# A change to a kernel

A Trainium2 kernel in Tile. Each change is traced through the code before it is run; then its result is given, and at the end why.

## The inputs

From the reference program:

~~~python
kernel_name = 'mk_metaformer_d2_conv_nchw256_4e8ece'
~~~

The reference program's inputs, by name, type and shape:

~~~text
x: float32 [2, 256, 64, 64]
L0_conv_w_qk: float32 [512, 256]
L0_conv_qk_g: float32 [512]
L0_conv_qk_b: float32 [512]
L0_conv_qk_m: float32 [512]
L0_conv_qk_v: float32 [512]
L0_conv_w_v: float32 [256, 256]
L0_conv_v_g: float32 [256]
L0_conv_v_b: float32 [256]
L0_conv_v_m: float32 [256]
L0_conv_v_v: float32 [256]
L0_conv_w_pe: float32 [256, 1, 5, 5]
L0_conv_pe_g: float32 [256]
L0_conv_pe_b: float32 [256]
L0_conv_pe_m: float32 [256]
L0_conv_pe_v: float32 [256]
L0_conv_w_proj: float32 [256, 256]
L0_conv_pr_g: float32 [256]
L0_conv_pr_b: float32 [256]
L0_conv_pr_m: float32 [256]
L0_conv_pr_v: float32 [256]
L0_ffn_U_i: float32 [256, 256]
L0_ffn_V_i: float32 [256, 256]
L0_ffn_b_i: float32 [256]
L0_ffn_U_f: float32 [256, 256]
L0_ffn_V_f: float32 [256, 256]
L0_ffn_b_f: float32 [256]
L0_ffn_U_c: float32 [256, 256]
L0_ffn_V_c: float32 [256, 256]
L0_ffn_b_c: float32 [256]
L0_ffn_U_o: float32 [256, 256]
L0_ffn_V_o: float32 [256, 256]
L0_ffn_b_o: float32 [256]
L1_conv_w_hw: float32 [32, 1, 3, 3]
L1_conv_b_hw: float32 [32]
L1_conv_w_w: float32 [32, 1, 1, 11]
L1_conv_b_w: float32 [32]
L1_conv_w_h: float32 [32, 1, 11, 1]
L1_conv_b_h: float32 [32]
L1_conv_ln_g: float32 [32]
L1_conv_ln_b: float32 [32]
L1_conv_in_proj_w: float32 [128, 32]
L1_conv_conv1d_w: float32 [64, 1, 4]
L1_conv_conv1d_b: float32 [64]
L1_conv_x_proj_w: float32 [34, 64]
L1_conv_dt_proj_w: float32 [64, 2]
L1_conv_dt_proj_b: float32 [64]
L1_conv_A_log: float32 [64, 16]
L1_conv_D: float32 [64]
L1_conv_out_proj_w: float32 [32, 64]
L1_ffn_gate_w: float32 [256, 8]
L1_ffn_gate_b: float32 [8]
L1_ffn_W1: float32 [8, 256, 512]
L1_ffn_b1: float32 [8, 512]
L1_ffn_W2: float32 [8, 512, 256]
L1_ffn_b2: float32 [8, 256]
~~~

## The kernel

This version passes the check below. Parts that the changes do not touch are left out, as marked.

~~~python
from contextlib import ExitStack
import numpy as np
import concourse.bass as bass
import concourse.tile as tile
from concourse import mybir
from concourse.bass import ds
from concourse.masks import make_identity
F32 = mybir.dt.float32
BF16 = mybir.dt.bfloat16
I32 = mybir.dt.int32
AF = mybir.ActivationFunctionType
ALU = mybir.AluOpType
AX = mybir.AxisListType
PSUM = bass.MemoryType.PSUM
P = 128
B, C, HH, WW = 2, 256, 64, 64
N = HH * WW
HEADS, HD, AREA = 8, 32, 4
NA = N // AREA
AROWS = HH // AREA
CH = 64
STEPS = N // CH
WARM = 14
# ... lines 24 to 26 left out
E, HID = 8, 512
TB, RB = 512, 256
# ... lines 29 to 38 left out
def window(d, size, lo=0, hi=None):
    hi = size if hi is None else hi
    return max(0, -(lo + d)), min(size, hi - lo - d)
class Shared:
    def __init__(self, tc, ctx, ap):
        nc = tc.nc
        cp = ctx.enter_context(tc.tile_pool(name="shared", bufs=1))
# ... lines 46 to 58 left out
        at = COL[name].start + i
# ... lines 60 to 70 left out
def area_attention(tc, sh, ap):
    nc, x = tc.nc, sh.x
    NM, NQ, GH = NA // P, NA // 512, HEADS // 2
    AREAS = [(b, a) for b in range(B) for a in range(AREA)]
    FULL, HALVES = slice(0, NA), [slice(512 * h, 512 * h + 512) for h in range(NQ)]
    with ExitStack() as ctx:
        cp = ctx.enter_context(tc.tile_pool(name="a_const", bufs=1))
        p1 = ctx.enter_context(tc.tile_pool(name="a_1", bufs=1))
# ... lines 79 to 81 left out
        ps2 = ctx.enter_context(tc.tile_pool(name="a_psum_2", bufs=1, space=PSUM))
        ctx.enter_context(tc.manual_schedule())
        for i, (b, a) in enumerate(AREAS):
# ... lines 85 to 88 left out
        for name in ("wq", "wk", "wv", "wpr"):
# ... lines 90 to 92 left out
        ones = cp.tile([P, HD], F32, name="ones")
        nc.gpsimd.memset(ones, 1.0)
# ... lines 95 to 98 left out
        held, xns, vhs, vts, qs, ks, kds, mxs, accs, ys, nms = ({} for _ in range(11))
        GROUPS = [(A, c) for A in range(len(AREAS)) for c in range(2)]
        HM = NM // NQ
# ... lines 102 to 107 left out
        def wide():
            return ps1.tile([P, 2, 512], F32, name="ps", tag="ps")
        def bank():
            return ps2.tile([P, 512], F32, name="po", tag="po")
        def temp(name, A):
            if (name, A) not in held:
                if early[0] is not None and A == 0:
# ... lines 115 to 118 left out
        def columns_of(half, part):
            return HALVES[half] if part is None else slice(512 * half + 256 * part, 512 * half + 256 * part + 256)
# ... lines 121 to 125 left out
        def area(A):
            b, a = AREAS[A]
            return x[:, :, b, a * NA : (a + 1) * NA]
        def average(src, to, half, more=None):
            ps = bank()
            for c in range(len(src)):
                nc.tensor.matmul(
                    ps, sh.mean_w, src[c][:, HALVES[half]], start=c == 0, stop=c == len(src) - 1
                )
            if more is None:
                nc.scalar.copy(to[:, HALVES[half]], ps)
            else:
                nc.scalar.activation(to[:, HALVES[half]], ps, AF.Identity, bias=more)
        def mean(A, half):
            average([area(A)[:, c] for c in range(2)], temp("pm", A), half)
        def mean_sum(A):
            mark(nc.vector.tensor_tensor(temp("pm", A), area(A)[:, 0], area(A)[:, 1], ALU.add))
# ... lines 143 to 148 left out
        def centre(A, c, at=FULL):
            if A not in xns:
                xns[A] = p1.tile([P, 2, NA], F32, name="xn")
            mark(nc.vector.tensor_tensor(xns[A][:, c, at], area(A)[:, c, at], temp("pm", A)[:, at], ALU.subtract))
        def square(A, c, at=FULL):
# ... lines 154 to 156 left out
        def root(A, part, at=FULL):
            n = (at.stop - at.start) // 32
            if part == 0:
# ... lines 160 to 163 left out
            elif part == 3:
                y = held.pop(("root", at.start))
# ... lines 166 to 169 left out
            else:
                cut = slice((part - 1) * n // 2, part * n // 2)
                y, t = held["root", at.start][:, cut], held["turned", at.start][:, cut]
                nc.gpsimd.tensor_tensor(y, t, minus_half.to_broadcast([P, n // 2]), ALU.pow)
        def scale(A, c, at=FULL):
# ... lines 175 to 177 left out
        def v_half(A, c, half):
            if A not in vhs:
                vhs[A] = p2.tile([P, 2, AROWS + 4, WW], F32, name="vh")
            ps, r0 = bank(), 2 + half * AROWS // NQ
            project(w["wv"], c, columns(xns[A]), HALVES[half], ps)
# ... lines 183 to 189 left out
        def v_tokens(A, c, half):
            blocks = bank().rearrange("p (m d) -> p m d", d=P)
            src = vhs[A][:, c, 2 : 2 + AROWS].rearrange("p r w -> p (r w)")
            if half == 0:
                vts[A, c] = p2.tile([P, NM, P], F32, name="vt")
# ... lines 195 to 198 left out
        def rows_of(wt, G, half, s, t, out, ps, part):
            A, c = GROUPS[G]
            ps = bank() if ps is None else ps
            at = columns_of(half, part)
# ... lines 203 to 205 left out
        def query(G, half, part=None, ps=None):
            if not part:
                if half == 0:
                    nms[G] = p2.tile([P, NQ, GH, NM], F32, name="nm")
                qs[G, half] = p2.tile([P, 512], F32, name=f"q{half}")
            rows_of(w["wq"], G, half, s_qk, t_qk, qs[G, half], ps, part)
        def key(G, half, ps=None):
# ... lines 213 to 220 left out
        CHUNKS += [(i, n) for i in range(HM, NM) for n in range(NQ)]
        def maxima(G, at):
            i, n = CHUNKS[at] if G == 0 else divmod(at, 2)
            keys = ks[G, n] if G == 0 else ks[G, 0] if n else kds[G]
            tiles, made = [wide(), wide()], []
            for h in range(GH):
                made.append(nc.tensor.matmul(
# ... lines 228 to 239 left out
            else:
                for h in range(GH):
# ... lines 242 to 246 left out
            return made[1].ins
        def join(G, half, eng=nc.gpsimd):
            nm = nms[G][:, :, :, HM * half : HM * half + HM]
            rest = p1.tile([P, GH, HM], F32, name="rest")
            parts = held["parts"] = p1.tile([P, GH, 3, HM], BF16, name="parts")
            least = nm[:, 0]
            if G == 0:
                nc.vector.tensor_tensor(rest, nm[:, 0], nm[:, 1], ALU.min)
                least = rest
            for i in range(2):
                eng.tensor_copy(parts[:, :, i], least)
                eng.tensor_tensor(rest if i == 0 else parts[:, :, 2], least, parts[:, :, i], ALU.subtract)
                least = rest
        def place(G, half):
            n = GH * 3 * HM
            ps = bank()[:n, :P]
            nc.tensor.matmul(
                ps, held.pop("parts").rearrange("p h k i -> p (h k i)"), ident_b, start=True, stop=True
            )
            rows = p1.tile([n, P], BF16, name="rows")
            nc.scalar.copy(rows, ps)
            mxs[G, half] = p1.tile([P, 512], BF16, name=f"mx{half}")
            for h in range(GH):
                nc.sync.dma_start(
                    mxs[G, half][HD * h : HD * h + 3].rearrange("k (i n) -> k i n", n=P),
                    rows[3 * HM * h : 3 * HM * (h + 1)],
                )
        def taps(A):
            vh, a = vhs[A], AREAS[A][1]
            for lower in range(2):
                for c in range(2):
# ... lines 278 to 283 left out
                    for k in range(25):
# ... lines 285 to 289 left out
                        part = accs[A, c][:, r0:r1, w0:w1]
                        mark(nc.vector.scalar_tensor_tensor(
                            part, vh[:, c, 2 + r0 + dy : 2 + r1 + dy, w0 + dx : w1 + dx],
                            w_pe[:, c, k : k + 1], part, ALU.mult, ALU.add,
                        ))
                        yield
# ... lines 296 to 304 stand in the diff
            to = area(A)[:, co]
            nc.scalar.activation(to, to, AF.Identity, bias=t_pr[:, co : co + 1])
        def scores(G, n, m):
            tiles, k = [wide(), wide()], ks[G, m // HM]
            for h in range(GH):
                at = slice(HD * h, HD * h + 3)
# ... lines 311 to 314 left out
            for h in range(GH):
# ... lines 316 to 319 left out
            exs = []
            for i in range(2):
                exs.append(pe.tile([P, 2, 512], F32, name=f"{'ex' if m % 4 else 'sx'}{i}", bufs=2))
                nc.scalar.activation(exs[i], tiles[i], AF.Exp, scale=HD**-0.5)
            return exs
        values_of = [None]
        def on_columns(to, h, lhs, exs, first, last):
            nc.tensor.matmul(
                to[head(h)], lhs, exs[h // 2][:, h % 2], start=first, stop=last, tile_position=(0, HD * h)
            )
        def values(G, n, m, exs):
            A, c = GROUPS[G]
            if m == 0:
                values_of[0] = ps2.tile([P, 512], F32, name="av_o")
            for h in range(GH):
                on_columns(values_of[0], h, vts[A, c][:, m, head(h)], exs, m == 0, m == NM - 1)
            if m == NM - 1:
# ... lines 337 to 346 stand in the diff
            nc.vector.reciprocal(small, turned.rearrange("p (k i) -> p k i", i=32)[:, :, 0])
            nc.vector.transpose(
                total.rearrange("p (k i) -> p k i", i=32), small.unsqueeze(2).to_broadcast([P, 512 // 32, 32])
            )
            mark(nc.vector.tensor_tensor(y, y, total, ALU.mult))
        with ExitStack() as own:
# ... lines 353 to 359 left out
            s_pr, t_pr = fold("pr", 2)
# ... lines 361 to 377 left out
            first, second = (norm(at, half) for half, at in enumerate(HALVES))
            next(first)
            next(first)
# ... lines 381 to 383 left out
            for _ in first:
                pass
            query(0, 0, None, wide()[:, 0])
            key(0, 0, wide()[:, 0])
# ... lines 388 to 394 left out
            for _ in second:
# ... lines 396 to 398 left out
            key(0, 1, wide()[:, 0])
# ... lines 400 to 409 left out
            place(0, 0)
# ... lines 411 to 417 left out
        BEFORE = {2: [(0, place, 1)], 14: [(1, place, 0)]}
        BEFORE_AREA = [{4: [(1, square_sum)], 10: [(1, scale, 1)]}, {}]
        BEHIND = [
# ... lines 421 to 426 left out
        BEHIND_AREA = [
            {
                0: [(1, mean_of_sum, 1)], 1: [(-1, shift, 0)], 3: [(0, v_tokens, 0, 1)],
                4: [(1, variance_of_sum, 0)], 5: [(1, variance_of_sum, 1), (-1, shift, 1)], 6: [(0, v_tokens, 1, 0)],
                7: [(-1, output, 0, 0)], 8: [(-1, output, 1, 0, 0)], 9: [(-1, output, 0, 1)],
                12: [(-1, output, 1, 0, 1)], 14: [(0, v_tokens, 1, 1)],
            },
            {
                1: [(1, v_half, 0, 0)], 3: [(1, v_half, 1, 0), (2, mean_sum)], 5: [(-1, output, 1, 1)],
# ... lines 436 to 439 left out
        LATE = {11: [(1, join, 0)], 15: [(2, key_difference), (1, join, 1)]}
        LATE_AREA = [
            {
                1: [(1, centre, 0), (1, centre, 1)], 2: [(1, square, 0)], 3: [(1, square, 1)],
                4: [(-1, add_taps, 1)], 5: [(1, root, 0)], 6: [(1, root, 1)], 7: [(1, root, 2)],
                9: [(1, root, 3), (1, scale, 0)],
            },
            {15: [(0, add_taps, 0)]},
        ]
        BEFORE_FIRST = {0: [(1, query, 1)], 5: [(0, place, 1)], 14: [(1, place, 0)]}
        BEHIND_FIRST = {**BEHIND[0], 0: [(1, key, 1)], 1: []}
        BEHIND_AREA_FIRST = {**BEHIND_AREA[0], 0: []}
        LATE_FIRST = {0: [(1, key_difference)], 3: [(0, join, 1)], **LATE}
        AHEAD = {t: [(1, t)] for t in range(16)}
        order = [(0, 8 + i) for i in range(8)] + [(1, i) for i in range(16)]
        AHEAD_FIRST = dict(AHEAD)
        for t in range(16):
            AHEAD_FIRST[t] = [order.pop(0) for _ in range(2 if t < 8 else 1)]
        TAPS = [
# ... lines 459 to 464 stand in the diff
        ]
        def works(G, t, *tables):
            A, c = GROUPS[G]
            mine, around = tables
            plan = [(f, G + k, a, len(GROUPS)) for k, f, *a in mine.get(t, ())]
            plan += [(f, A + k, a, len(AREAS)) for k, f, *a in around.get(t, ())]
            for f, at, a, end in plan:
                if 0 <= at < end:
                    f(at, *a)
        at_end = mybir.DependencyInfo(mybir.DependencyClass.Sync, mybir.DependencyReason.DATA)
        pending, due, total = None, {}, None
        conv = iter(())
        for g in range(16 * len(GROUPS)):
            G, t = divmod(g, 16)
            A, c = GROUPS[G]
            n, m = divmod(t, NM)
# ... lines 481 to 493 stand in the diff
                if G + k < len(GROUPS):
                    mm = maxima(G + k, at)
            if m == 0:
# ... lines 497 to 543 stand in the diff
    nc.vector.tensor_scalar(f, v, eps, None, ALU.add)
    nc.vector.tensor_scalar(a, f, -0.5, None, ALU.mult)
    nc.vector.tensor_scalar(i, f.bitcast(I32), 1, None, ALU.logical_shift_right)
    nc.vector.tensor_copy(f, i)
    nc.vector.tensor_scalar(f, f, -1.0, float(0x5F3759DF), ALU.mult, ALU.add)
    nc.vector.tensor_copy(i, f)
    y = i.bitcast(F32)
    yield y
    for _ in range(3):
# ... lines 553 to 557 left out
def three_parts(nc, pool, rest, name):
# ... lines 559 to 561 left out
    part = pool.tile(shape, BF16, name=f"{name}_part")
    for i in range(3):
        nc.vector.tensor_copy(part, rest)
        nc.vector.tensor_copy(parts[32 * i : 32 * i + 1], part[32 * i : 32 * i + 1])
        if i < 2:
            nc.vector.tensor_tensor(rest, rest, part, ALU.subtract)
    return parts
def recurrence(tc, sh, ap, mx, chunks):
    nc, x, tok = tc.nc, sh.x, sh.tok
    xn, xrows = mx.xn, mx.xrows
    M, K = B * CH, 4
    AFTER, EARLY = STEPS - 16, 4
    with ExitStack() as ctx:
        cp = ctx.enter_context(tc.tile_pool(name="r_const", bufs=1))
# ... lines 576 to 582 left out
        def halve():
            for k in range(2):
                for c in range(2):
                    nc.vector.tensor_scalar(v[:, k, c], v[:, k, c], 0.5, None, ALU.mult)
# ... lines 587 to 595 left out
        def normalise(tag, steps, again):
            with ExitStack() as own:
# ... lines 598 to 635 left out
                ready, last = measure(raw.pop(0)), None
                for g, j in enumerate(steps):
                    if g + 2 < len(steps):
                        raw[g + 2] = turn(steps[g + 2])
                    now, ready = ready, measure(raw.pop(g + 1)) if g + 1 < len(steps) else None
                    back = scale(*now)
                    if last is not None:
                        nc.scalar.copy(*last)
                    last = xs[:, :, j : j + K].rearrange("p c k m -> p c (k m)"), back.rearrange("p c k m -> p c (k m)")
                nc.scalar.copy(*last)
# ... lines 646 to 649 left out
        def run(pool, ps, m, xin, h, hc, houts, beside=None, ahead=None, kept=None, onward=None):
            late = len(houts) - (WARM if kept is not None else 0)
            def begin(j):
                banks = [ps.tile([P, 4, P], F32, name=f"z{c}") for c in range(2)]
                z = [[t[:, g, :m] for g in range(3)] for t in banks]
                if j >= late:
                    apart = beside.bank()
                    held = kept(j - late).rearrange("p c (g m) -> p c g m", g=3)
                    for c in range(2):
                        z[c][1] = apart[:, c, :m]
# ... lines 660 to 662 left out
                    nc.tensor.matmul(
                        apart[:, :, :m], sh.ident, held[:, :, 1], start=True, stop=False, skip_group_check=True
# ... lines 665 to 674 left out
            def gates(now, c, t=None, some=tuple(reversed(GATES))):
                t = pool.tile([P, 3, m], F32, name=f"t{c}") if t is None else t
                for g in some:
# ... lines 678 to 681 left out
            def next_cell(t, c):
                cell = pool.tile([P, m], F32, name=f"cell{c}")
                nc.vector.scalar_tensor_tensor(cell, t[:, 0], 1.0, t[:, 2], ALU.add, ALU.mult)
                if hc is not None:
# ... lines 686 to 694 left out
            def shift(a):
                return a.rearrange("p (b s) -> p b s", b=B)[:, :, : CH - 1]
            z, banks = begin(0)
            for j, out in enumerate(houts):
# ... lines 699 to 703 left out
                for c, g, k in order if h is not None else ():
# ... lines 705 to 708 left out
                turned = beside.turn(j - 1) if beside is not None and j else None
                if ahead is not None and ahead.main:
# ... lines 711 to 713 left out
                if ahead is not None and not ahead.main:
# ... lines 715 to 726 left out
                else:
                    parts = []
                    for c in range(2):
# ... lines 730 to 733 left out
                        if onward is None or j + 1 < len(houts):
                            two_states(out[:, c], hc_new[:, c], *parts[c])
                        else:
                            two_states(*(a[:, c, :, 1:] for a in onward[0]), *(shift(a) for a in parts[c]))
                    if onward is not None and j + 1 == len(houts):
                        for c in range(2):
                            two_states(*(a[:, c] for a in onward[1]), *parts[c])
                if turned is not None:
                    beside.add(j - 1, turned)
                    beside.tick(j > 56, j >= late)
                if ahead is not None:
                    ahead.after(j, here, banks)
                h, hc = out, hc_new
            if beside is not None:
                beside.add(len(houts) - 1, beside.turn(len(houts) - 1))
            return h, hc
        class Ahead:
            def __init__(self, xp, ps):
# ... lines 752 to 756 left out
                self.main, self.kept = False, {}
            def bank(self):
                return self.ps.tile([P, 2, C], F32, name="two", tag="two")
            def head(self, made):
                self.made = made
                self.pairs = [*range(STEPS - WARM, STEPS, 2), *range(AFTER, STEPS - WARM, 2)]
                dummy = made.tile([P, 1], F32, name="dummy")
                self.minus_half = made.tile([P, 1], F32, name="minus_half")
                nc.gpsimd.memset(self.minus_half, -0.5)
                nc.scalar.activation(dummy, sh.eps5, AF.Sqrt)
                self.take(0)
                self.measure(0)
                self.take(1)
                for i, eng, to in ((0, nc.vector, self.raw(-1)), (1, nc.gpsimd, self.raw(1))):
                    at = self.steps(i)
                    inv, less = self.inv[:, at], self.less[:, at]
                    if i == 1:
                        self.measure(1)
                    nc.scalar.activation(inv, self.mv[:, at, 1], AF.Sqrt, bias=sh.eps5)
                    nc.vector.reciprocal(inv, inv)
                    nc.vector.scalar_tensor_tensor(less, self.mv[:, at, 0], -1.0, inv, ALU.mult, ALU.mult)
                    self.head_scale(eng, i, to)
# ... lines 779 to 785 stand in the diff
                self.pool_root(self.steps(i))
                self.head_scale(nc.gpsimd, i, self.raw(i))
            def pool_root(self, at):
                inv, less = self.inv[:, at], self.less[:, at]
                nc.gpsimd.tensor_scalar(inv, self.mv[:, at, 1], 1e-5, None, ALU.add)
                nc.gpsimd.tensor_tensor(inv, inv, self.minus_half.to_broadcast([P, at.stop - at.start]), ALU.pow)
# ... lines 792 to 795 left out
            def take(self, i):
                self.turn_head(i)
                self.keep_head(i)
            def turn_head(self, i):
                self.taken = self.bank()
# ... lines 801 to 816 left out
            def head_back(self, i, xt):
                two = self.bank().rearrange("p a (b m) -> p a b m", b=2)
# ... lines 819 to 821 left out
            def back(self, j):
                if self.main:
# ... lines 824 to 829 left out
                for j0 in range(4 * (j - 1), 4 * j, 2) if 0 < j <= AFTER // 4 else ():
                    two = self.bank()
# ... lines 832 to 836 left out
            def turn_back(self, q):
                two = self.bank().rearrange("p c k -> p (c k)")[:, :C].rearrange("p (c m) -> p c m", c=2)
                back_step(two, self.xt.pop(q))
                self.back_at = q, two
            def keep_u(self, i, z):
                held = xs[:, 1, 4 + 6 * (i % 4) : 10 + 6 * (i % 4)].rearrange("p a m -> p (a m)")
                held = held.rearrange("p (c n) -> p c n", c=2)
                for c in range(2):
                    nc.scalar.copy(held[:, c], z[c][:, 0:3].rearrange("p g m -> p (g m)"))
                nc.sync.dma_start(mx.u_rows[i], held)
            def fetch_u(self, i):
                held = xs[:, :, 3 * i : 3 * i + 3].rearrange("p c a m -> p c (a m)")
# ... lines 849 to 854 stand in the diff
                    self.keep_u(j + 1, z)
                if self.main and 30 <= j < 30 + WARM:
                    self.fetch_u(j - 30)
                if not self.main and j + 2 < len(self.pairs):
                    self.keep_head(j + 2)
                    self.measure(j + 2)
                    self.head_root(j + 2)
                if not self.main:
                    self.measure_turned()
                if not self.main and j + 1 < len(self.pairs):
                    self.head_back(j + 1, self.raw(j + 1))
                if not self.main and j == 7:
                    mx.prepare(self.made, self.bank()[:, 0, : B * DI])
                if self.main and EARLY <= j + 2 < AFTER or not self.main and j >= WARM - EARLY:
                    q, two = self.back_at
                    nc.scalar.copy(xs[:, :, q], two)
                if self.main:
# ... lines 872 to 903 left out
        class Beside:
# ... lines 905 to 907 left out
            def bank(self):
                return self.ps.tile([P, 2, C], F32, name="two", tag="two")
            def turn(self, j):
                turned = self.bank()[:, 0]
# ... lines 912 to 914 left out
            def add(self, j, turned):
# ... lines 916 to 921 left out
                if j + 1 in self.ends:
                    by_pool = self.minus_half is not None and STEPS - WARM <= j < STEPS - 1
                    self.roots.append((self.pool_root if by_pool else self.root)(self.start, j + 1, self.mv))
                    self.start = j + 1
            def pool_root(self, j0, j1, mv):
                n, part = j1 - j0, slice(j0, j1)
# ... lines 928 to 930 left out
                nc.gpsimd.tensor_tensor(mx.less[:, part], mv[:, :n, 0], inv[:, :n], ALU.mult)
                nc.gpsimd.tensor_scalar(mx.less[:, part], mx.less[:, part], -1.0, None, ALU.mult)
                nc.gpsimd.tensor_scalar(mx.more[:, part], inv[:, :n], 1.0, None, ALU.add)
                self.norms += [(j0 + i, inv[:, i : i + 1]) for i in range(n)]
                yield
            def root(self, j0, j1, mv):
                n, part = j1 - j0, slice(j0, j1)
# ... lines 938 to 940 left out
                else:
                    y = self.pool.tile([P, n], F32, name="last")
# ... lines 943 to 946 left out
                nc.vector.scalar_tensor_tensor(mx.less[:, part], mv[:, :n, 0], -1.0, y, ALU.mult, ALU.mult)
                nc.vector.tensor_scalar(mx.more[:, part], y, 1.0, None, ALU.add)
                self.norms += [(j0 + i, inv[:, i : i + 1]) for i in range(n)]
                yield
            def norm(self):
                w, inv = self.norms.pop(0)
# ... lines 953 to 956 left out
            def add_norm(self, by_pool=False):
                w = self.left.pop(0)
# ... lines 959 to 963 left out
            def half_stats(self):
                while self.rest_of:
                    w = self.rest_of.pop(0)
                    nc.vector.bn_stats(mx.half[:, w, 0], tok[:, w, :P])
            def step(self):
                if self.roots and next(self.roots[0], self) is self:
                    self.roots.pop(0)
            def tick(self, fast=False, by_pool=False):
                if self.left:
                    self.add_norm(by_pool)
                for _ in range(1 + fast):
# ... lines 975 to 985 left out
        if chunks:
            made = ctx.enter_context(tc.tile_pool(name="r_made", bufs=1))
            mx.begin()
            sp = ctx.enter_context(tc.tile_pool(name="r_step", bufs=2))
# ... lines 990 to 993 left out
            first = cp.tile([P, 2, 2, M], F32, name="first")
            nc.gpsimd.memset(first, 0.0)
            ahead.head(made)
            guess, one = mx.guess, mx.one
            nc.gpsimd.memset(one, 1.0)
            tail = [xs[:, :, j] for j in range(STEPS - WARM, STEPS)]
            outs = [lambda: sp.tile([P, 2, M], F32, name="hw")] * WARM
            ways = (
                [first[:, i].rearrange("p c (b s) -> p c b s", b=B) for i in range(2)],
                [guess[:, i] for i in range(2)],
            )
            run(sp, ps, M, tail, None, None, outs, None, ahead, None, ways)
            ahead.main = True
# ... lines 1007 to 1010 left out
            h, hc = run(sp, ps, M, steps, first[:, 0], first[:, 1], steps, beside, ahead, ahead.kept.get)
            beside.rest()
            for i, t in enumerate((h, hc)):
                nc.vector.tensor_tensor(guess[:, i], guess[:, i], t, ALU.subtract)
            for b in range(B):
                last = slice(CH * (b + 1) - 1, CH * (b + 1))
                nc.gpsimd.memset(guess[:, :, :, last], 0.0)
            return beside.left
        mx.begin()
        with ExitStack() as own:
            made = own.enter_context(tc.tile_pool(name="r_made2", bufs=1))
            pc = own.enter_context(tc.tile_pool(name="r_psum_made", bufs=1, space=PSUM))
            own.enter_context(tc.manual_schedule())
            mx.prepare(made, pc.tile([P, 512], F32, name="made")[:, : B * DI])
            nc.gpsimd.memset(xn[:, :, 0:1], 0.0)
            nc.gpsimd.memset(xn[:, :, WW + 1 :], 0.0)
            halve()
        normalise("2", range(0, STEPS, K), True)
        load_tokens()
        with ExitStack() as own:
            wp = own.enter_context(tc.tile_pool(name="r_seq", bufs=1))
            sp = own.enter_context(tc.tile_pool(name="r_seq_step", bufs=2))
# ... lines 1033 to 1055 left out
def states_off(tc, guess, one, flag, ps):
# ... lines 1057 to 1065 left out
    total = ps.tile([P, 512], F32, name="total", tag="m")
    nc.tensor.matmul(total[0:1, 0:1], good, one[:, 0:1], start=True, stop=True)
    yield
    nc.vector.tensor_scalar(flag, total[0:1, 0:1], float(off.shape[1] * P), None, ALU.is_lt)
    yield
class Mixers:
    def __init__(self, tc, ctx, sh, ap, half, xrows):
# ... lines 1073 to 1075 left out
        cp = ctx.enter_context(tc.tile_pool(name="m_const", bufs=1))
# ... lines 1077 to 1085 left out
        self.half = half
# ... lines 1087 to 1097 left out
        self.ones = cp.tile([96, P], BF16, name="m_ones")
# ... lines 1099 to 1106 left out
        at = 4 * B * DI
# ... lines 1108 to 1114 left out
    def prepare(self, tp, both):
# ... lines 1116 to 1122 left out
        nc.tensor.matmul(both, *self.parts, start=True, stop=True)
        nc.vector.tensor_copy(self.w_dt, both)
# ... lines 1125 to 1133 left out
        nc.gpsimd.memset(self.ones, 1.0)
# ... lines 1135 to 1137 left out
    def add_norm(self, eng, w):
        part = self.sh.tok[:, w, :P]
        eng.tensor_scalar(part, part, self.more[:, w : w + 1], self.less[:, w : w + 1], ALU.mult, ALU.add)
    def convolutions(self, pool, ps):
        nc, xn, tok = self.tc.nc, self.xn, self.sh.tok
        def bank(name):
            return ps().tile([P, 512], F32, name=name, tag="m")
        def begin(at, n):
            pc = bank("pc").rearrange("p (c w) -> p c w", w=WW)[:, :n]
            bias = self.b_conv[:, at : at + n].unsqueeze(2).to_broadcast([96, n, WW])
            nc.tensor.matmul(pc, self.ones, bias, start=True, stop=False, skip_group_check=True)
# ... lines 1149 to 1170 left out
        def turn(at):
            pt = bank("pt").rearrange("p (i m) -> p i m", m=P)
# ... lines 1173 to 1198 left out
        bands = [at for at, _ in pieces if at is not None]
        ready = [fetch(*bands.pop(0))]
        for at, work in pieces:
            w = ready.pop(0) if at is not None else None
            if not ready and bands:
                ready.append(fetch(*bands.pop(0)))
# ... lines 1205 to 1208 left out
    def centre(self, pool, lo, hi, wide):
# ... lines 1210 to 1216 left out
        wide.tensor_tensor(halves, halves, m.unsqueeze(3).to_broadcast(all_), ALU.subtract)
        sq = pool.tile(all_, F32, name=f"c_sq{n}")
        if wide is nc.gpsimd:
            wide.tensor_tensor(sq, halves, halves, ALU.mult)
# ... lines 1221 to 1224 left out
        if wide is nc.gpsimd:
            nc.vector.tensor_scalar(v, v, 1.0 / GC, None, ALU.mult)
            *_, v = root_steps(nc, pool, v, few, 1e-5)
# ... lines 1228 to 1231 left out
        wide.tensor_tensor(halves, halves, v.unsqueeze(3).to_broadcast(all_), ALU.mult)
        yield
    def run(self, left, check=None):
# ... lines 1235 to 1238 left out
        with ExitStack() as ctx:
            p1 = ctx.enter_context(tc.tile_pool(name="m_1", bufs=1))
# ... lines 1241 to 1246 left out
            def bank(name):
                return psum[0].tile([P, 512], F32, name=name, tag="m")
            def temp(name):
                tag = "wm" if name == "rows" and temps[-1] is pt else name
# ... lines 1251 to 1254 left out
            def before_line(now, before):
                xl = now["xl"] = p2.tile([P, 4 + ML], F32, name="xl")
                if before is None:
# ... lines 1258 to 1261 left out
            def line(now, i):
                now["line"] = []
                for h in range(2):
                    part = bank("part")
                    now["line"].append(part)
                    for c in range(4):
                        at = CN * i + 4 * h + c
                        for half in range(2):
                            for b in range(B):
                                r = slice(64 * b, 64 * b + 64)
                                to = part[GC * b : GC * (b + 1), c * P : (c + 1) * P]
# ... lines 1273 to 1278 left out
            def line_out(now, apart):
                g, b_ = (sh.col(n, 0, 0, BC) for n in ("ln_g", "ln_b"))
                for h, part in enumerate(now.pop("line")):
                    for up in range(2):
                        to = now["xl"][BC * up : BC * (up + 1), 3 + up + 512 * h : 3 + up + 512 * (h + 1)]
                        if apart and up:
                            nc.vector.tensor_scalar(to, part[:BC], g, b_, ALU.mult, ALU.add)
                        else:
                            nc.scalar.activation(to, part[:BC], AF.Identity, scale=g, bias=b_)
            def gate(now, at):
                pz = now["pz", at.start] = bank("pz")
                to = slice(3 + at.start, 3 + at.stop)
                nc.tensor.matmul(pz, self.w_in[:BC, BD : 2 * BD], now["xl"][:BC, to], start=True, stop=True)
            def gate_out(now):
                zs = now["zs"] = p1.tile([P, ML], F32, name="zs")
                each_half(lambda at: nc.scalar.activation(zs[:, at], now.pop(("pz", at.start)), AF.Silu))
            def inner(now, at):
                pu = now["pu", at.start] = bank("pu")
# ... lines 1297 to 1299 left out
            def inner_out(now):
                u = now["u"] = p1.tile([P, ML], F32, name="u")
                each_half(
                    lambda at: nc.scalar.activation(u[:, at], now.pop(("pu", at.start)), AF.Silu, bias=sh.col("c1_b"))
                )
            def b_and_c(now, at):
                pbc = now["pbc", at.start] = bank("pbc")
# ... lines 1307 to 1322 left out
            def step_sizes(now, at):
                pd = now["pd", at.start] = bank("pd")
                nc.tensor.matmul(pd, self.w_dt, now["u"][:, at], start=True, stop=True)
            def absolute(now):
                e, _ = now["e"], now["top"] = temp("e"), temp("top")
# ... lines 1328 to 1330 left out
            def positive(now, at, apart):
                pd = now.pop(("pd", at.start))
                if apart:
# ... lines 1334 to 1351 left out
            def whole(now, eng):
# ... lines 1353 to 1356 left out
            parts = [{} for _ in range(N // ML)]
            first = parts[0]
            last = len(parts) - 1
            with ExitStack() as own:
                pool = own.enter_context(tc.tile_pool(name="m_pre", bufs=1))
                psum[0] = own.enter_context(tc.tile_pool(name="m_psum_m", bufs=8, space=PSUM))
                temps.append(own.enter_context(tc.tile_pool(name="m_pre_t", bufs=1)))
                before_line(first, None)
# ... lines 1365 to 1367 left out
                for _ in range(3):
# ... lines 1369 to 1376 left out
                line(first, 0)
                line_out(first, True)
                each_half(lambda at: inner(first, at))
                inner_out(first)
                nc.scalar.activation(self.a_neg, sh.prm[:, COL["A_log"]], AF.Exp)
                nc.gpsimd.tensor_scalar(self.a_neg, self.a_neg, -1.0, None, ALU.mult)
                for _ in others:
# ... lines 1384 to 1386 left out
                each_half(lambda at: step_sizes(first, at))
                absolute(first)
                exponent(first, False)
                each_half(lambda at: positive(first, at, True))
                nc.vector.tensor_scalar(first["wm"], first["e"], 1.0, None, ALU.add)
                logarithm(first)
                each_half(lambda at: b_and_c(first, at))
                b_first(first, nc.vector.tensor_copy)
                each_half(lambda at: b_rest(first, at))
                nc.vector.tensor_scalar(first["wm"], first["wm"], -1.0, None, ALU.add)
                lost(first, nc.vector)
                b_second(first)
                c_out(first, 0)
                found(first, nc.vector)
# ... lines 1401 to 1465 left out
                nc.vector.tensor_tensor(to, to, parts[i].pop("po"), ALU.add)
            def beside(i, n):
                now, new = parts[i], parts[i + 1] if i < last else None
# ... lines 1469 to 1536 left out
def experts(tc, sh, ap, out, half, left):
    nc, tok = tc.nc, sh.tok
    NH, T, K = HID // P, B * N, TB // P
    NBLK = 2 * T // RB + E - 1
    TILES, J = T // P, RB // P
    OFTEN = 2 * T // RB + E // 2
    NB = NBLK + NBLK % 2
    with ExitStack() as ctx:
        cp = ctx.enter_context(tc.tile_pool(name="e_const", bufs=1))
# ... lines 1546 to 1562 left out
        place = cp.tile([P, RB], BF16, name="place")
        nc.vector.tensor_copy(place, numbers)
        counted = cp.tile([P, NB, 2], BF16, name="counted")
# ... lines 1566 to 1585 left out
        best, total = (cp.tile([P, TILES], F32, name=n) for n in ("best", "total"))
        work = cp.tile([P, 2, TILES], F32, name="work")
        held = ctx.enter_context(ExitStack())
# ... lines 1589 to 1595 left out
        def normalise(p2, logits, halves):
            with ExitStack() as own:
# ... lines 1598 to 1701 left out
                last = gates(3)
# ... lines 1703 to 1710 left out
        def choose(p1, logits, half):
            at = slice(half * TILES // 2, (half + 1) * TILES // 2)
            pr, left, *picks = (t[:, at] for t in p1)
            of, first = (work[:, i, at] for i in range(2))
# ... lines 1715 to 1748 left out
        def route():
            with ExitStack() as own:
                p1 = own.enter_context(tc.tile_pool(name="e_r1", bufs=1))
# ... lines 1752 to 1758 left out
                with tc.tile_pool(name="e_n2", bufs=4) as p2:
                    normalise(p2, logits, [lambda h=h: choose(chosen, logits, h) for h in range(2)])
                ps = own.enter_context(tc.tile_pool(name="e_psum_r", bufs=1, space=PSUM))
                both = p1.tile(full, BF16, name="both")
                nc.vector.tensor_tensor(both, picks[0], picks[1], ALU.add)
                count = ps.tile([P, E * TILES], F32, name="count")
# ... lines 1765 to 1779 left out
                ones = p1.tile([P, E], F32, name="ones")
# ... lines 1781 to 1790 left out
                slots = p1.tile([P, TILES, 2], F32, name="slots")
# ... lines 1792 to 1794 left out
                whole = p1.tile([P, TILES, 2], I32, name="whole")
                part = p1.tile([P, TILES, 2], I32, name="part")
# ... lines 1797 to 1819 left out
                wide = [t.rearrange("p i t e -> p (i t e)").bitcast(BF16) for t in pairs]
# ... lines 1821 to 1865 left out
                space = ps.tile([P, J, C], F32, name="py")[:, 0] if lo == 0 else None
# ... lines 1867 to 1897 left out
                    py = ps.tile([P, J, C], F32, name="py")
# ... lines 1899 to 1955 left out
        def combine():
            with ExitStack() as own:
# ... lines 1958 to 1960 left out
                for g in range(T // TB):
                    b, n0 = g * TB // N, g * TB % N
                    y = [p4.tile([P, K, C], F32, name=f"y{i}") for i in range(2)]
                    for i in range(2):
                        at = i * T + g * TB
                        got = nc.sync.dma_start(y[i], results[at : at + TB].rearrange("(p k) d -> p k d", k=K))
                        for put in puts:
                            tc.add_manual_dep(got.ins, put, landed, reason="all results first")
                    po = ps.tile([P, 2, P, K], F32, name="po")
# ... lines 1970 to 1993 left out
def body(tc, ap, out):
    with ExitStack() as ctx:
        sh = Shared(tc, ctx, ap)
        area_attention(tc, sh, ap)
        own = ctx.enter_context(tc.tile_pool(name="statistics", bufs=1))
        half = own.tile([P, WW, 2, 6], F32, name="half")
# ... lines 2000 to 2028 left out
    for to in range(HH):
# ... lines 2030 to 2102 left out
~~~

## The check

Each version is built for the chip and then run in the instruction-level simulator with its race detector on. The run must end, and the outputs must be finite and agree with the reference within bounds. A version can fail by a data race, a semaphore race, a deadlock, NaN or inf, wrong values, a read of memory that it has not written, or a refusal by the build. The simulator fills memory that was never written with NaN and refuses most reads of bytes that still belong to an earlier tile. Tile gives a tile its slot at its first write; tiles of one tag take their slots in the order in which the code first writes them, while other ready work may be reordered; a deadlock over slots is found when the kernel is built. The race detector takes semaphore waits and drains, with what follows from them, as order. Queue order serves between TensorE's matmuls and transposes, except in the row-tile case below; on another engine it does not order a compute instruction's write after an earlier compute instruction's read, whatever the distance. It also counts as data races, when nothing orders them, two engines on one PSUM bank and 32-partition quadrant, reads included; two matmuls from different row tiles of one tiling mode into one bank and quadrant; and two Pool instructions in which different Q7 cores both read or both write the same 16 partitions, the cores being counted from each operand's start partition. A wait on an engine's compute instruction covers its earlier compute instructions. Most reads of SBUF or PSUM bytes last written under another tensor's name are refused, padding included.

## Change 1, to the kernel above

~~~diff
--- before.py
+++ after.py
@@ -296,9 +296,9 @@
         def add_taps(A, c):
             y = ys[A, c]
             mark(nc.vector.tensor_tensor(y, y, accs.pop((A, c)).rearrange("p r w -> p (r w)"), ALU.add))
-        def output(A, co, half, part=None):
+        def output(A, co, half, part=None, apart=False):
             at = columns_of(half, part)
-            ps, to = bank()[:, : at.stop - at.start], area(A)[:, co, at]
+            ps, to = (wide()[:, 0] if apart else bank())[:, : at.stop - at.start], area(A)[:, co, at]
             project(w["wpr"], co, lambda k: ys[A, k], at, ps)
             mark(nc.vector.scalar_tensor_tensor(to, ps, s_pr[:, co : co + 1], to, ALU.mult, ALU.add))
         def shift(A, co):
@@ -337,10 +337,18 @@
                 if n == 0:
                     ys[A, c] = p3.tile([P, NA], F32, name="y")
                 nc.scalar.copy(ys[A, c][:, HALVES[n]], values_of[0])
-        def sums(G, n, exs):
-            ps = bank()
-            for h in range(GH):
-                on_columns(ps, h, ones, exs, True, True)
+        counted = [None]
+        def count_up(n, m, exs, whole):
+            if m == 1:
+                counted[0] = bank()
+            for some in {0: (), 2: (), 5: (whole, exs)}.get(m, (exs,)):
+                for h in range(GH):
+                    on_columns(counted[0], h, ones, some, m == 1, m == NM - 1)
+        def sums(G, n, exs, ps=None, made=False):
+            if not made:
+                ps = bank() if ps is None else ps
+                for h in range(GH):
+                    on_columns(ps, h, ones, exs, True, True)
             y, turned, total = ys[GROUPS[G]][:, HALVES[n]], exs[0][:, 0], exs[0][:, 1]
             nc.vector.transpose(turned, ps)
             small = p1.tile([P, 512 // 32], F32, name="small")
@@ -459,6 +467,9 @@
             [3, 0, 1, 1, 1, 0, 1, 2, 2, 0, 0, 2, 3, 1, 2, 0],
             [5, 1, 2, 1, 3, 0, 3, 2, 3, 1, 2, 2, 3, 1, 2, 0],
         ]
+        TAPS_LAST = [3, *[2] * 14, 0]
+        BEHIND_AREA_LAST = {5: [(-1, output, 1, 1, None, True)], 10: [(0, shift, 0)], 13: [(0, shift, 1)]}
+        LATE_AREA_LAST = {12: [(0, add_taps, 0)]}
         TAPS_FIRST = [
             [0, 0, 0, 0, 1, 1, 1, 1, 1, 1, 2, 2, 3, 2, 3, 2],
             [2, 1, 2, 2, 2, 2, 2, 2, 2, 1, 2, 2, 2, 2, 2, 2],
@@ -481,13 +492,14 @@
             new = G == 0
             if t == 0 and c == 0:
                 conv = taps(A)
-            if g == 16 * len(GROUPS) - 3:
-                for co in range(2):
-                    to = area(A)[:, co]
-                    nc.vector.tensor_scalar(to, to, t_pr[:, co : co + 1], None, ALU.add)
+            tail = G == len(GROUPS) - 1
             exs = scores(G, n, m)
             if pending is not None:
                 values(*pending)
+                if pending[0] == len(GROUPS) - 1:
+                    count_up(*pending[1:], first)
+                    if t == NM:
+                        sums(G, 0, total, counted[0], True)
             works(G, t, BEFORE_FIRST if new else BEFORE, BEFORE_AREA[c])
             mm, last_op = None, latest[0]
             for k, at in (AHEAD_FIRST if new else AHEAD).get(t, ()):
@@ -497,47 +509,57 @@
                 first = exs
             if m % 4 == 0:
                 total = exs
-            if m % 4 == 3:
+            if m % 4 == 3 and not tail:
                 add = nc.gpsimd.tensor_tensor(total[1], total[1], pending[3][1], ALU.add)
                 if mm is not None:
                     tc.add_manual_dep(add.ins, mm.name, at_end, reason="beside the reductions")
                     tc.add_manual_dep(add.ins, last_op.name, at_end, reason="beside the reductions")
-            for i in ((), (0, 1), (0,), (0, 1))[m % 4]:
+            for i in ((0, 1) if m == 2 else ()) if tail else ((), (0, 1), (0,), (0, 1))[m % 4]:
                 nc.gpsimd.dma_start(total[i], exs[i], accum_op=ALU.add)
-            count = (TAPS_FIRST if A == 0 else TAPS)[c][t]
+            count = TAPS_LAST[t] if tail else (TAPS_FIRST if A == 0 else TAPS)[c][t]
             if t % 2 == 0:
                 for _ in range(count):
                     next(conv, None)
-            works(G, t, BEHIND_FIRST if new else BEHIND[c], BEHIND_AREA_FIRST if new else BEHIND_AREA[c])
+            around = BEHIND_AREA_FIRST if new else BEHIND_AREA_LAST if tail else BEHIND_AREA[c]
+            works(G, t, BEHIND_FIRST if new else BEHIND[c], around)
             if g in due:
-                sums(*due.pop(g))
+                sums(*due.pop(g), wide()[:, 0] if tail else None)
             if t % 2:
                 for _ in range(count):
                     next(conv, None)
-            if m in (5, 6):
+            if m in (5, 6) and not tail:
                 mark(nc.vector.tensor_tensor(total[m - 5], total[m - 5], first[m - 5], ALU.add))
-            works(G, t, LATE_FIRST if new else LATE, LATE_AREA[c])
+            works(G, t, LATE_FIRST if new else LATE, LATE_AREA_LAST if tail else LATE_AREA[c])
             pending = G, n, m, exs
-            if m == NM - 1:
+            if m == NM - 1 and not tail:
                 due[g + 3] = G, n, total
-        values(*pending)
         last = len(AREAS) - 1
         acc = accs.pop((last, 1)).rearrange("p r w -> p (r w)")
-        for half, at in enumerate(HALVES):
-            if half == 1:
-                for g in sorted(due):
-                    sums(*due[g])
+        def with_taps(at):
             y = ys[last, 1][:, at]
             nc.vector.tensor_tensor(y, y, acc[:, at], ALU.add)
-            outs = [wide()[:, 0] for _ in range(2)]
-            for k in range(2):
-                for co, ps in enumerate(outs):
-                    nc.tensor.matmul(
-                        ps, w["wpr"][:, k, co * P : (co + 1) * P], ys[last, k][:, at], start=k == 0, stop=k == 1
-                    )
+        def outputs(at, outs, k):
+            for co, ps in enumerate(outs):
+                nc.tensor.matmul(
+                    ps, w["wpr"][:, k, co * P : (co + 1) * P], ys[last, k][:, at], start=k == 0, stop=k == 1
+                )
+        def take(at, outs):
             for co, ps in enumerate(outs):
                 to = area(last)[:, co, at]
                 nc.vector.scalar_tensor_tensor(to, ps, s_pr[:, co : co + 1], to, ALU.mult, ALU.add)
+        with_taps(HALVES[0])
+        values(*pending)
+        count_up(*pending[1:], first)
+        sums(len(GROUPS) - 1, 1, total, counted[0], True)
+        both = wide()
+        outs = [both[:, 0], both[:, 1]], [wide()[:, 0] for _ in range(2)]
+        for k in range(2):
+            outputs(HALVES[0], outs[0], k)
+        outputs(HALVES[1], outs[1], 0)
+        with_taps(HALVES[1])
+        take(HALVES[0], outs[0])
+        outputs(HALVES[1], outs[1], 1)
+        take(HALVES[1], outs[1])
 def root_steps(nc, pool, v, shape, eps, name="ir"):
     a, f, t = (pool.tile(shape, F32, name=f"{name}_{n}") for n in "aft")
     i = pool.tile(shape, I32, name=f"{name}_i")
@@ -779,7 +801,6 @@
                     if i == 0:
                         self.head_back(0, to)
                 nc.scalar.activation(dummy, sh.eps5, AF.Tanh)
-                halve()
             def steps(self, i):
                 return slice(self.pairs[i], self.pairs[i] + 2)
             def head_root(self, i):
@@ -849,6 +870,8 @@
                 nc.sync.dma_start(held, mx.u_rows[i])
                 self.kept[i] = held
             def after(self, j, now, z):
+                if not self.main and j == 0:
+                    halve()
                 if not self.main and j == 0:
                     self.keep_u(0, now)
                 if not self.main and z is not None:
~~~

### Trace

1. The hunks in order.
 - `output` gains `apart`, which takes its PSUM from `wide()` (tag "ps", `[P, 2, 512]`, two banks) instead of `bank()` (tag "po", one bank).
 - `count_up` is new. It accumulates ones-matmuls over `m` into one "po" tile, `counted[0]`. `sums` gains `ps` and `made`.
 - New tables `TAPS_LAST`, `BEHIND_AREA_LAST`, `LATE_AREA_LAST`.
 - The loop's special bias add at `g == 16*len(GROUPS)-3` goes; `tail` is set for the last group; `count_up` and `sums` follow `values(*pending)`.
 - In the tail, the Pool adds into `total[1]`, most accumulating DMAs, the vector adds of `first` and the `due` entry are dropped.
 - The end of the loop is rewritten: `with_taps`, `outputs`, `take`.
 - `halve()` moves from the end of `Ahead.head` to `after(0)` with `main` false.

2. Sizes. B=2, AREA=4 give 8 areas and 16 groups; NA=1024, NM=8, NQ=2. Group 15 is A=7, c=1, g=240..255; t=0..7 is n=0, t=8..15 is n=1. The exponentials carry the name `ex` where `m % 4` is nonzero and `sx` where it is zero, two buffers each per half i. So ex tiles are m=1,2,3,5,6,7 and sx tiles m=0,4.

3. Is every exponential counted exactly once in the tail? At m=0, `first = exs` and `total = exs`; at m=4, `total` becomes exs4. The line `nc.gpsimd.dma_start(total[i], exs[i], accum_op=ALU.add)` runs in the tail for m=2 only, into exs0, both halves. So `first` = e0+e2. `count_up` counts m=1 (e1), nothing for 0 and 2, 3 (e3), 4 (e4), 5 (`whole`=first, then e5), 6, 7. The sum is e0..e7, once each, and e4 stays unmodified. The start flag is on m=1 and the stop on m=7. Counts close.

4. Is `first` still the right tile when used? `count_up(*pending[1:], first)` runs at the next g, before `if m == 0: first = exs`. Pending m=5 is handled at m=6, where first is e0. For pending m=7 at t=8, `count_up` needs no `first`. `pending = G, n, m, exs`, so `pending[1:]` matches `n, m, exs`. At t=8 `sums(G, 0, total, counted[0], True)` also precedes `total = exs`, so `total` is still e4 of n=0. At t=0 of group 15, pending belongs to group 14, so the guard skips it.

5. Slots of sx. e0 of n=0 is read last by the count at t=6, and e4 is used as scratch by `sums` at t=8. With two buffers, the sx of t=8 takes e0's slot, whose readers (values at t=1, the count at t=6) are all written before. The sx at t=12 takes e4's slot, whose last access is in `sums` at t=8. At t=0 of group 15, sx takes the slot of group 14's n=1 m=0 tile, and t=4 takes the slot of its m=4 tile (`total`), used by the due `sums` at g=239+3=242, t=2. That is before t=4. At t=3 group 14's n=0 `due` was popped long before (g=231+3=234). Closes.

6. Slots of ex. e1 (t=1), e2 (t=2), e3 (t=3) rotate over two. The slot for e3 waits on readers of e1: values and count at t=2, written before scores at t=3. e5 takes e2's slot; e2's readers are values at t=3 and the DMA at t=2. Each is already issued. Closes.

7. The "po" tag has how many buffers? `ps2` has `bufs=1`, and `bank()` names its tag "po"; `av_o` is a second tag there, one bank each. The pool of `wide()`, `ps1`, is opened in a left-out line. `counted[0]` holds the sole "po" slot from its first matmul (pending m=1, issued at t=2) until the transpose in `sums` (t=8), and again from t=10 to the end. Any `bank()` tile written inside those spans would wait for a release that comes later in a queue, under `manual_schedule`. So every `bank()` user in group 15 must be listed.

8. `bank()` users in the tail.
 - `BEFORE = {2: [(0, place, 1)], 14: [(1, place, 0)]}`: at t=2 `works` runs after `count_up`? Pending at t=2 has m=1, so `count_up` takes `counted[0] = bank()` and issues four matmuls before `works(G, t, BEFORE, ...)`. Then `place(15, 1)` runs: `ps = bank()[:n, :P]` and a matmul into it. At 0 <= 15 < 16 the plan keeps it.
 - `place(1, …)` at t=14 aims at group 16 and is dropped.

9. Does `place(15, 1)` deadlock? Its tile needs the "po" slot, held by `counted[0]`, whose release depends on all accessors, the last being `sums` at t=8. `place` fills `mxs[15, 1]`, the mx rows for columns `half`=1. Line `rows`, the copy and the DMA follow. The tile's matmul on TensorE comes in code order before the count matmuls of t=4 onward, which also are on TensorE. With a release that needs those later matmuls, the queue would stand still.

10. Is that the case for certain? `place` for group G at t=2 serves `half`=1 of the maxima; HM=NM//NQ=4 and `join(G, 1)` is at LATE t=15 of the previous group, so the parts exist and the call is live. The `if 0 <= at < end` test passes with at=15. For `place` as written to avoid the slot, `bank()` would need a second buffer. The printed lines say `ps2 = ... tile_pool(name="a_psum_2", bufs=1, space=PSUM)` and `ps2.tile([P, 512], F32, name="po", tag="po")` with no `bufs`, so one slot.

11. Correction to be tested: could the order inside t=2 put `place` first? Loop order is `exs = scores(G, n, m)`, `values(*pending)`, the count, then `works(... BEFORE ...)`. At t=2, what is pending? `pending = G, n, m, exs` is set at the end of each trip, so at t=2 it is the trip t=1, with m=1. `count_up` with m == 1 therefore does take the bank at t=2, ahead of `place`. The due `sums` of group 14 at g=242 uses `wide()[:, 0]` in the tail, which shows the "po" slot was meant to be kept free, but `place` has no such argument.

12. Could the tile scheduler move `place` ahead? Tiles of one tag are first written in code order, so `counted[0]` gets the slot first and `place`'s tile second. `place`'s tile can be placed only after `counted[0]` is released. If other ready work could be moved past `place`, the scores at t=3 (m=3) onward use "ps" tiles and the count could finish; the halting question is whether anything through t=8 needs `place`. `scores` takes `at = slice(HD * h, HD * h + 3)` rows, which are `mxs` rows, and chooses a half by n. `mxs[G, half]` is `[P, 512]` over queries: `HM*half` indexes query chunks, so half 1 is the queries of n=1.

13. So n=0 scores (t=0..7) do not need `place(15,1)`; n=1 scores do, from t=8. At t=8 `scores` is written before `count_up` of m=7 and before the `sums` that frees the slot. Those count matmuls depend on e7 only, not on n=1 scores, so in a free dataflow order the cycle would not close. But `ctx.enter_context(tc.manual_schedule())` covers the whole function, which points to written order per engine: `place`'s matmul then stands at TensorE ahead of the t=4 count matmuls that its slot waits for. The cycle is: `place` matmul waits for the transpose of `counted[0]`; the transpose waits for the m=7 count; that matmul stands behind `place` on TensorE.

14. Other "po" users in the tail: `BEHIND_AREA_LAST` replaces `output(-1, 1, 1)` by `apart=True`, and shifts use no bank. `BEHIND[1]` is left out. `maxima` targets group 16 and is dropped. Of the printed tables `place` is the one `bank()` user left.

15. End of the loop. `values(*pending)` for m=7 copies `ys[7,1]` half 1; `with_taps(HALVES[0])` needs `sums` n=0 done at t=8, which holds, and `acc` complete: `TAPS_LAST` gives 3+28=31 taps in group 15, and the rest come earlier in group 14 (`TAPS[0]`, 18) for a 50-step generator plus left-out lines; 18+31=49 yields at 49 steps, and taps yields 2*25 per c over two c, 100 in all. Group 14 uses the first `TAPS` row (18) only if the unseen structure agrees; row 2 sums to 34, so 18+34=52 in the passing code against 49. The left-out lines 278 to 289 decide, and the two-half cut makes an exact count unclear.

16. `both` puts two accumulation groups in two different banks (512 fp32 each), so start flags do not clash. `outs` holds two more "ps" tiles; three `wide()` tiles in all. With two "ps" slots the third tile's first matmul, `outputs(HALVES[1], outs[1], 0)`, would precede `take(HALVES[0], outs[0])`. `ps1`'s buffers stand in a left-out line; eight banks less two leave at most three wide slots, so it may fit.

17. `halve()` scales `v` on VectorE at `after(0)`; its reader lies in later code, after j=0 of the first run. The first run with `main` false is itself a reader candidate: `order if h is not None` uses weights, and h is None at j=0. Tile orders the in-place write and its readers, so only the value depends on the left-out lines.

18. Weighing. The "po" slot conflict of step 13 is met at the build, ahead of any value. It rests on `bufs=1`, on `place(15, 1)` being live at t=2 after `count_up`, and on in-order TensorE under manual scheduling. The tap count and the `halve` move are open but later. The forecast is a deadlock over the "po" slot found when the kernel is built.

Verdict before the run: it deadlocks (chance of passing: 14 in 100).

### Result

The version deadlocked.

~~~text
DeadlockException: Deadlock detected!
Tile po_9932 (needed by I-9933, InstMatmult from kernel.py::263) is waiting for a slot of tag 'po' (without tag= or offset=, a tile's tag is its name) of pool 'a_psum_2' (bufs=1); all of that tag's slots are held by po_9927.
If the tiles on a line above must be live at the same time, raise bufs= for their tag or give some of them another tag.
  line 2122, in kernel: with tile.TileContext(nc) as tc:
~~~

## Trying a fix

Steps 8 to 13 found it: `po_9932`, first written by I-9933 at line 263, fits the tile of `place(15, 1)`; `po_9927` fits `counted[0]`, taken earlier at t=2. A repair must let `place` use the `bufs=1` slot before `count_up` does.

~~~diff
--- before.py
+++ after.py
@@ -497,9 +497,9 @@
             if pending is not None:
                 values(*pending)
-                if pending[0] == len(GROUPS) - 1:
-                    count_up(*pending[1:], first)
-                    if t == NM:
-                        sums(G, 0, total, counted[0], True)
             works(G, t, BEFORE_FIRST if new else BEFORE, BEFORE_AREA[c])
+            if pending is not None and pending[0] == len(GROUPS) - 1:
+                count_up(*pending[1:], first)
+                if t == NM:
+                    sums(G, 0, total, counted[0], True)
             mm, last_op = None, latest[0]
             for k, at in (AHEAD_FIRST if new else AHEAD).get(t, ()):
~~~

At t=2 `place` writes its tile first, and the copy into `rows` frees the slot before the count of m=1. Every count stays in its trip, ahead of the updates of `first` and `total`, so the sums and exponential slots hold. No other printed tail call takes `bank()` meanwhile. Left-out `BEHIND` entries, the buffers of `wide()` and the moved `halve()` remain risks, but each looks likely to fit. Chance of passing: 77 in 100.

The patched version passed the check.

The run confirms that freeing "po" before `counted[0]` takes it lifts the deadlock, and it shows no second fault; the patched version was not run on a chip. The patch cures the fault and keeps the change. "A repair must let `place` use the `bufs=1` slot" is too strong: `place` could instead ask `wide()` for its tile.

## Why change 1 failed

The deciding rule comes from the check and the message: tiles of one tag are first written in written order, and with `bufs=1` the second waits until the first is released. Before the change each "po" tile of `sums` had its last use inside its own call, so `place` found a slot whose release did not depend on TensorE work written after it.

On a chip. The build stops while the instructions are being ordered, so no program exists and nothing reaches a chip.

The trace in hindsight. Steps 8 to 13 decided it. Step 13 took from `manual_schedule` that written order is kept per engine; the deadlock bears that out for TensorE.

Step 15 is false in its sums: "`TAPS[0]`, 18" is 19, "row 2 sums to 34" is 31, "18+31=49" is 50, and "18+34=52" is 50. `TAPS_LAST` also gives 31, so the tap budget of 50 is unchanged. Its "100 in all" is unlikely to hold either: `conv` is advanced only 50 times before the next area replaces it, and the kernel passes, so the left-out lines of `taps` likely skip some of the loop's steps.

Steps 14, 16 and 17 left doubts on omitted lines (`BEHIND[1]`, the buffers of "ps", the readers of `v`). The patched version has the same code there and passes, which closes them for the simulator.

To carry over. When a change makes a tile live across several loop trips, list every call that asks for its tag in those trips, including calls reached through schedule tables the change leaves alone. Where such a call must wait for a slot, check that the work which frees the slot does not itself stand behind that call.
